# A change to a kernel

A Trainium2 kernel in raw Bass. Each change is traced through the code before it is run; then its result is given, and at the end why.

## The inputs

From the reference program:

~~~python
kernel_name = 'mk_seq_postln_d1_jaxref_r8_0b10b1'
~~~

The reference program's inputs, by name, type and shape:

~~~text
L0_attn_x: float32 [4, 1024, 128]
L0_attn_W_qkv: float32 [128, 3072]
L0_attn_W_f: float32 [64, 64]
L0_attn_b_f: float32 [64]
L0_attn_W_out: float32 [1024, 128]
L0_attn_b_out: float32 [128]
L0_ffn_W_exp: float32 [128, 512]
L0_ffn_b_exp: float32 [512]
L0_ffn_up_weights: float32 [9, 256, 2, 2]
L0_ffn_up_bias: float32 [512]
L0_ffn_down_weights: float32 [9, 256, 2, 2]
L0_ffn_W_con: float32 [512, 128]
L0_ffn_b_con: float32 [128]
L0_ffn_down_bias: float32 [128]
~~~

## The kernel

This version passes the check below. Parts that the changes do not touch are left out, as marked.

~~~python
import concourse.bass as bass
from concourse import mybir
from contextlib import ExitStack
def postln_linear_attention_butterfly_ffn_kernel(
    nc: bass.Bass,
    x: bass.AP,
    W_qkv: bass.AP,
    W_f: bass.AP,
    b_f: bass.AP,
    W_out: bass.AP,
    b_out: bass.AP,
    W_exp: bass.AP,
    b_exp: bass.AP,
    up_weights: bass.AP,
    up_bias: bass.AP,
    down_weights: bass.AP,
    W_con: bass.AP,
    b_con: bass.AP,
    down_bias: bass.AP,
    out: bass.AP,
):
    fp32 = mybir.dt.float32
    fp32r = mybir.dt.float32r
    ALU = mybir.AluOpType
    ACT = mybir.ActivationFunctionType
    BATCH, N, C = x.shape
    D = W_f.shape[0]
    HD = W_out.shape[0]
    HID = W_exp.shape[1]
    STAGES = up_weights.shape[0]
    PAIRS = HD // 128
    TILES = N // 128
    CH = 512
    CHUNKS = N // CH
    STEPS = CHUNKS * PAIRS
    QUADS = CH // 128
    QT = N // 4
    HT = HID // 128
    ALLCH = BATCH * CHUNKS
    SUMS = TILES - 1
    NORM_EPS = 1e-6
    LN_EPS = 1e-5
# ... lines 43 to 45 left out
    with ctx:
        def sb(name, shape, dt=fp32):
            return ctx.enter_context(nc.sbuf_tensor(name, shape, dt))
        def pb(name, shape):
            return ctx.enter_context(nc.psum_tensor(name, shape, fp32))
        def sem(name):
            return ctx.enter_context(nc.semaphore(name))
# ... lines 53 to 57 left out
        wup_h = sb("wup_h", [128, HID], fp32r)
        wup_l = sb("wup_l", [128, HID], fp32r)
# ... lines 60 to 76 left out
        bdn_col = sb("bdn_col", [128, 1])
# ... lines 78 to 104 left out
        x1T = sb("x1T", [128, BATCH * N])
        stats = sb("stats", [128, QUADS, 6])
        mean_var = sb("mean_var", [128, QUADS, 2])
        var_eps = sb("var_eps", [128, QUADS])
        rstd = sb("rstd", [128, QUADS])
        y_up = sb("y_up", [128, HID])
        y_bias = sb("y_bias", [1, HID])
        y_dn = sb("y_dn", [128, HID])
        coef_up = sb("coef_up", [128, 2 * HID])
        coef_dn = sb("coef_dn", [128, 2 * HID])
        term = sb("term", [128, 2, HID])
        bias_term = sb("bias_term", [1, 2, HID])
        coef_scratch = nc.dram_tensor("coef_scratch", [2, STAGES, 2 * HID], fp32, kind="Internal").ap()
        stats2 = sb("stats2", [128, QUADS, 6])
        mean_var2 = sb("mean_var2", [128, QUADS, 2])
        var_eps2 = sb("var_eps2", [128, QUADS])
        rstd2 = sb("rstd2", [128, QUADS])
        q_flat = q[:, :, :].rearrange("p a n -> p (a n)")
        wqkv_raw = q_flat[:, 0:3 * HD]
        wout_diag = q_flat[:, 3 * HD:5 * HD].rearrange("p (a h c) -> p a h c", a=PAIRS, h=2)
        wT = q_flat[:, 5 * HD:8 * HD]
        wcon_raw = attnT[:, :].rearrange("p (a c) -> p a c", a=HT)
        term_dve = [attnT[:, :], x1[:, :, :].rearrange("p t c -> p (t c)")]
        hid = [[k[:, 0, :], k[:, 1, :]], [kx[:, :], k_total[:, :]]]
        hid_h = [[k_h[:, 0, :], k_h[:, 1, :]],
                 [x_h[:, :, :].rearrange("p t c -> p (t c)"), x_l[:, :, :].rearrange("p t c -> p (t c)")]]
        hid_l = [[k_l[:, 0, :], k_l[:, 1, :]],
                 [wk_h[:, :], wk_l[:, :]]]
        def tile_of(pairs, i):
            return pairs[i // 2][:, (i % 2) * CH:(i % 2 + 1) * CH]
        yT = y_up[:, :]
        y_out = [term[:, r, :].rearrange("p (t c) -> p t c", t=QUADS) for r in range(2)]
        pz = pb("pz", [128, 2 * CH])
        pa = pb("pa", [128, 2 * CH])
        pq = pb("pq", [128, 2 * CH])
        pc = pb("pc", [128, CH])
        pd = pb("pd", [128, CH])
        ring = [pz[:, 0:CH], pz[:, CH:2 * CH], pq[:, 0:CH], pq[:, CH:2 * CH]]
        early_ring = [pz[:, 0:CH], pz[:, CH:2 * CH], pa[:, CH:2 * CH]]
        xT_banks = [pz[:, 0:CH], pd[:, :]]
        s_wk = [sem(f"k_weights_half_{n}_loaded") for n in range(2)]
        s_wq = sem("q_weights_loaded")
        s_wv = sem("v_weights_loaded")
        s_wf = sem("wf_loaded")
        s_wout = sem("wout_loaded")
        s_bf = sem("bf_loaded")
        s_bias = sem("biases_loaded")
        s_xs = sem("xs_loaded")
        s_xres = sem("xres_loaded")
        s_wffn = sem("ffn_weights_loaded")
# ... lines 155 to 194 left out
        s_rh = sem("recip_hi")
# ... lines 196 to 220 left out
        s_wuh = sem("wup_hi")
        s_wul = sem("wup_lo")
# ... lines 223 to 227 left out
        s_g = sem("hidden_gelu")
# ... lines 229 to 232 left out
        s_y = sem("yT_done")
        s_yt = sem("y_transposed")
        s_st2 = sem("stats2_done")
        s_mv2 = sem("mean_var2_done")
        s_ve2 = sem("var_eps2_done")
        s_rs2 = sem("rstd2_done")
        s_yo = sem("y_normalised")
        s_out = sem("out_stored")
        HALF_STEPS = STEPS // 2
        HID_POOL = HT - 1
        def wait_qn_lo(eng, b, a):
            eng.wait_ge(s_qnld if a % 2 else s_qnlp, b * HALF_STEPS + a // 2 + 1)
        FIRST = 1
        SLOTS = FIRST + PAIRS + 1
        PER_SLOT = 3
        EARLY_Q = PER_SLOT * (SLOTS - TILES)
        def spreads(s):
            return [2 * (s - FIRST), 2 * (s - FIRST) + 1] if FIRST <= s < FIRST + PAIRS else []
        def adds(s):
            return [2 * (s - FIRST - 1), 2 * (s - FIRST - 1) + 1] if FIRST < s <= FIRST + PAIRS else []
        def early_q(s):
            return range(PER_SLOT * (s - TILES), PER_SLOT * (s - TILES + 1)) if s >= TILES else []
        COPY_SLOT = FIRST + 5
        TURN_SLOT = TILES
        PART_SLOT = FIRST + 2
        PRE = 3
        PER_TURN = (STAGES - PRE) // (BATCH - 1)
        def q_bank(b, i):
            if isinstance(b, int):
                return ring[2 + i % 2]
            return ring[i % 2] if i < EARLY_Q else ring[i % 4]
        def first_q(s):
            return [2 * (s - 2), 2 * (s - 2) + 1] if s < TILES else [2 * (TILES - 2) + s - TILES]
        LAST_UP = {1: [0, 1], 2: [2, 3], 3: [4, 5], 4: [6], 5: [7], 8: [8], 9: [9]}
        LAST_DOWN = {6: [0, 1], 7: [2, 3]}
        block = ctx.enter_context(nc.Block())
        @block.sync
        def _(sp):
            def column(dst, src):
                sp.dma_start(dst, src.rearrange("(p o) -> p o", o=1)).then_inc(s_bias, 16)
            def weights(part, done):
                cols = slice(part * HD, (part + 1) * HD)
                sp.dma_start(wqkv_raw[:, cols], W_qkv[:, cols]).then_inc(done, 16)
# ... lines 276 to 286 left out
            for h in range(2):
                sp.dma_start(wout_diag[h * D:(h + 1) * D, :, h, :], wo[h, :, :, :]).then_inc(s_wout, 16)
            sp.dma_start(y_up[:, :], W_exp).then_inc(s_wffn, 16)
            sp.dma_start(y_bias[:, :], b_exp.rearrange("(a n) -> a n", a=1)).then_inc(s_wffn, 16)
            sp.dma_start(wcon_raw, W_con.rearrange("(a p) c -> p a c", p=128)).then_inc(s_wffn, 16)
            def reorder(way, st):
                w = [up_weights, down_weights][way][st, :, :, :]
                src = w.rearrange("(hi lo) i j -> lo hi (i j)", lo=1 << st)
                dst = coef_scratch[way, st, :].rearrange("(lo hi f) -> lo hi f", lo=1 << st, f=4)
                sp.dma_start(dst, src).then_inc(s_order, 16)
            def load_up(n):
                if n:
                    sp.wait_ge(s_up, 3 * n)
                    sp.wait_ge(s_ub, 3 * n)
                row = coef_scratch[0, n, :].rearrange("(o n) -> o n", o=1)
                sp.dma_start(coef_up[:, :], row.to_broadcast([128, 2 * HID])).then_inc(s_cu, 16)
            def load_down(n):
                if n:
                    sp.wait_ge(s_dn, 3 * n)
                row = coef_scratch[1, STAGES - 1 - n, :].rearrange("(o n) -> o n", o=1)
                sp.dma_start(coef_dn[:, :], row.to_broadcast([128, 2 * HID])).then_inc(s_cd, 16)
            def reorder_steps(first, end):
                for n in range(first, end):
                    reorder(0, n)
                    reorder(1, STAGES - 1 - n)
                sp.wait_ge(s_order, 32 * end)
# ... lines 313 to 324 left out
            def load_xs(b):
                sp.wait_ge(s_xTp, CHUNKS * b)
                sp.wait_ge(s_xh, b)
                sp.wait_ge(s_xl, b)
                sp.dma_start(xs[:, :, :], xs_view[b, :, :, :]).then_inc(s_xs, 16)
# ... lines 330 to 350 left out
        def _(pool):
# ... lines 352 to 369 left out
            def up_part(n, j):
                w = coef_up[:, :].rearrange("p (j i f) -> p i j f", i=2, f=2)
                y = y_up[:, :].rearrange("p (o j f) -> p o j f", o=1, f=2)
                if j < 2:
                    if j == 0:
                        pool.wait_ge(s_cu, 16 * (n + 1))
                    g.tensor_tensor(term[:, j, :].rearrange("p (i j) -> p i j", i=2), w[:, :, :, j],
                                    y[:, :, :, j].to_broadcast([128, 2, HID // 2]), ALU.mult).then_inc(s_up, 1)
                else:
                    pool.wait_ge(s_up, 3 * n + 2)
                    g.tensor_tensor(y_up[:, :], term[:, 0, :], term[:, 1, :], ALU.add).then_inc(s_up, 1)
                    pool.wait_ge(s_up, 3 * n + 3)
            def up_step(n):
                for j in range(3):
                    up_part(n, j)
            def down_step(n):
                w = coef_dn[:, :].rearrange("p (j i f) -> p i j f", i=2, f=2)
                y = y_dn[:, :].rearrange("p (i j o) -> p i j o", i=2, o=1)
                pool.wait_ge(s_cd, 16 * (n + 1))
                pool.wait_ge(s_dn, 3 * n)
                for i in range(2):
                    g.tensor_tensor(term[:, i, :].rearrange("p (j f) -> p j f", f=2), w[:, i, :, :],
                                    y[:, i, :, :].to_broadcast([128, HID // 2, 2]), ALU.mult).then_inc(s_dn, 1)
                pool.wait_ge(s_dn, 3 * n + 2)
                g.tensor_tensor(y_dn[:, :], term[:, 0, :], term[:, 1, :], ALU.add).then_inc(s_dn, 1)
                pool.wait_ge(s_dn, 3 * n + 3)
            def x_lo(b):
                pool.wait_ge(s_xh, b + 1)
                g.tensor_tensor(x_l[:, :, :], xs[:, :, :], x_h[:, :, :].bitcast(fp32), ALU.subtract).then_inc(s_xl, 1)
            def k_sum(b, s):
                if s == 0:
                    return
                pool.wait_ge(s_k, b * TILES + s + 1)
                if s == 1:
                    if not isinstance(b, int):
                        pool.wait_ge(s_kcol, b)
                    g.tensor_tensor(k_total[:, :], k[:, 0, :], k[:, 1, :], ALU.add).then_inc(s_ks, 1)
                else:
                    pool.wait_ge(s_ks, b * SUMS + s - 1)
                    g.tensor_tensor(k_total[:, :], k_total[:, :], k[:, s % 2, :], ALU.add).then_inc(s_ks, 1)
            def qn_lo(b, a):
                if a % 2:
                    return
                pool.wait_ge(s_qnh, b * STEPS + a + 1)
                g.tensor_tensor(qn_l[:, a % 4, :], qn[:, a % 2, :], qn_h[:, a % 4, :].bitcast(fp32),
                                ALU.subtract).then_inc(s_qnlp, 1)
            def ln_rstd(c, ve, rs, mv, s_in, s_mid, s_done):
                pool.wait_ge(s_in, QUADS * (c + 1))
                g.tensor_tensor(ve, mv, ln_eps[:, :].to_broadcast([128, QUADS]), ALU.add).then_inc(s_mid, 1)
                pool.wait_ge(s_mid, c + 1)
                g.tensor_tensor(rs, ve, minus_half[:, :].to_broadcast([128, QUADS]), ALU.pow).then_inc(s_done, 1)
            def rstd_1(c):
                ln_rstd(c, var_eps[:, :], rstd[:, :], mean_var[:, :, 1], s_mv, s_ve, s_rs)
            def rstd_2(c):
                ln_rstd(c, var_eps2[:, :], rstd2[:, :], mean_var2[:, :, 1], s_mv2, s_ve2, s_rs2)
            def hidden_lo(c, r, tiles):
                for i in tiles:
                    pool.wait_ge(s_gh, 2 * c + i // 2 + 1)
                    g.tensor_tensor(tile_of(hid_l[r], i), tile_of(hid[r], i), tile_of(hid_h[r], i).bitcast(fp32),
                                    ALU.subtract).then_inc(s_glp, 1)
            pool.wait_ge(s_wffn, 48)
            x_lo(0)
            up_step(0)
            parts = [(n, j) for n in range(1, PRE) for j in range(3)]
            for s in range(1, TILES):
                k_sum(0, s)
                if s >= 2:
                    up_part(*parts[s - 2])
            with pool.Fori(0, BATCH - 1) as b:
                x_lo(b + 1)
                n = PRE + PER_TURN * b
                for s in range(SLOTS):
                    if s <= FIRST:
# ... lines 443 to 451 left out
                rstd_1(CHUNKS * b + 1)
                for m in range(1, PER_TURN):
                    down_step(n + m)
                    up_step(n + m)
# ... lines 456 to 475 left out
            def turn(c, r):
                hidden_lo(c + 1, 1 - r, [0])
                rstd_2(c - 1)
                hidden_lo(c + 1, 1 - r, range(1, HID_POOL))
# ... lines 480 to 488 left out
        def _(pe):
            t = nc.tensor
            def product(dst, pairs, start, stop):
                for n, (lhsT, rhs) in enumerate(pairs):
                    last = t.matmul(dst, lhsT, rhs, start=start and n == 0, stop=stop and n == len(pairs) - 1)
                return last
            def split(dst, lhs, rhs, start=True, stop=True):
                (lh, ll), (rh, rl) = lhs, rhs
                return product(dst, [(lh, rh), (lh, rl), (ll, rh)], start, stop)
            def transpose_tiles(dst, src):
                for i in range(QUADS):
                    last = t.transpose(dst[:, i * 128:(i + 1) * 128], src(i), ident[:, :])
                return last
            def transpose_weights(grp, dst):
                pe.wait_ge([s_wq, s_wq, *s_wk, s_wv, s_wv][grp], 16)
                transpose_tiles(dst, lambda i: wqkv_raw[:, (grp * 4 + i) * 128:(grp * 4 + i + 1) * 128])\
                    .then_inc(s_wT, 1)
            def fold_wf(grp, dst):
                for i in range(4):
                    col = (grp * 4 + i) * 128
                    last = t.matmul(dst[:, i * 128:(i + 1) * 128], wT[:, col:col + 128], wf_diag[:, :],
                                    start=True, stop=True)
                last.then_inc(s_fold, 1)
            def transpose_x(n, banks):
                pe.wait_ge(s_xs, 16 * (n + 1))
                for half in range(2):
                    transpose_tiles(banks[half], lambda i: xs[:, 4 * half + i, :]).then_inc(s_xTp, 1)
            def project_k(b, s):
                if s % QUADS == 0:
                    pe.wait_ge(s_xTh, CHUNKS * b + s // QUADS + 1)
                    pe.wait_ge(s_xTl, CHUNKS * b + s // QUADS + 1)
                tok = slice(s * 128, (s + 1) * 128)
                for half in range(2):
                    if s:
                        pe.wait_ge(s_kb, b * 2 * TILES + 2 * (s - 1) + half + 1)
                    cols = slice(half * CH, (half + 1) * CH)
                    split(pz[:, cols], (xT_h[:, tok], xT_l[:, tok]), (wk_h[:, cols], wk_l[:, cols])).then_inc(s_kp, 1)
            def add_kx(b, s):
                pe.wait_ge(s_kh, b * TILES + s + 1)
# ... lines 528 to 556 left out
            def ksum(b):
                pe.wait_ge(s_kx, b + 1)
                pe.wait_ge(s_ks, SUMS * (b + 1))
                for p in range(PAIRS):
                    last = t.matmul(pa[:, p:p + 1], k_total[:, p * 128:(p + 1) * 128], ones[:, :],
                                    start=True, stop=True)
                last.then_inc(s_kcol, 1)
            def add_norm(b, p):
                if p == 0:
                    pe.wait_ge(s_kcm, b + 1)
                    if not isinstance(b, int):
                        pe.wait_ge(s_atc, CHUNKS * b)
                pe.wait_ge(s_q, b * STEPS + CHUNKS * (p + 1))
                for j in range(4):
                    last = t.matmul(pc[32 * j:32 * j + 32, 0:QT], ksum_cols[:, p, :],
                                    q[:, p, j * QT:(j + 1) * QT], start=p == 0, stop=p == PAIRS - 1)
                if p == PAIRS - 1:
                    last.then_inc(s_np, 1)
            def head_maps(b):
                pe.wait_ge(s_kx, b + 1)
                for p in range(PAIRS):
                    for h in range(2):
                        last = t.matmul(pa[h * D:(h + 1) * D, p * 128:(p + 1) * 128],
                                        kx[:, (2 * p + h) * D:(2 * p + h + 1) * D], vo[:, 2 * p + h, :],
                                        start=True, stop=True)
                last.then_inc(s_m, 1)
            def spread(b, a):
                c, p = a // PAIRS, a % PAIRS
                if p == 0:
                    pe.wait_ge(s_rp, 4 * b + 2 * c + 2)
                if a >= 2:
                    pe.wait_ge(s_qn, b * STEPS + a - 1)
                sel = select[:, 2 * p:2 * p + 2, :].rearrange("p h m -> p (h m)")
                t.matmul(pq[:, (a % 2) * CH:(a % 2 + 1) * CH], sel, recip_parts[:, c * CH:(c + 1) * CH],
                         start=True, stop=True).then_inc(s_rb, 1)
            def add_attn(b, a):
                c, p = a // PAIRS, a % PAIRS
                if a == 0:
                    pe.wait_ge(s_ml, b + 1)
                if a == PAIRS:
                    pe.wait_ge(s_atc, CHUNKS * b + 1)
                pe.wait_ge(s_qnh, b * STEPS + a + 1)
                wait_qn_lo(pe, b, a)
                split(pc[:, :], (m_h[:, p, :], m_l[:, p, :]), (qn_h[:, a % 4, :], qn_l[:, a % 4, :]),
                      p == 0, p == PAIRS - 1).then_inc(s_at, 1)
            def transpose_attn(c, dst):
                pe.wait_ge(s_atc, c + 1)
                transpose_tiles(dst, lambda i: attnT[:, i * 128:(i + 1) * 128]).then_inc(s_att, 1)
            def transpose_x1(c, dst):
                pe.wait_ge(s_x1, c + 1)
                transpose_tiles(dst, lambda i: x1[:, i, :]).then_inc(s_x1t, 1)
            pe.wait_ge(s_const, 2)
            transpose_weights(2, pz[:, 0:CH])
# ... lines 610 to 640 left out
            for s in range(2, TILES + 2):
# ... lines 642 to 645 left out
                if s == 2:
                    pe.wait_ge(s_wffn, 48)
                    transpose_tiles(pd, lambda i: wcon_raw[:, i, :]).then_inc(s_wct, 1)
                for i in first_q(s)[1:]:
                    project_q(0, i)
# ... lines 651 to 710 left out
            pe.wait_ge(s_dn, 3 * STAGES)
            transpose_tiles(pd, lambda i: y_dn[:, i * 128:(i + 1) * 128]).then_inc(s_wdt, 1)
            def up_tile(c, r, i, bank):
                if i == 0:
                    pe.wait_ge(s_fxh, c + 1)
                    pe.wait_ge(s_fxl, c + 1)
                cols = slice(i * 128, (i + 1) * 128)
                tok = slice(r * CH, (r + 1) * CH)
                split(bank, (wup_h[:, cols], wup_l[:, cols]), (xT_h[:, tok], xT_l[:, tok])).then_inc(s_h, 1)
            def up(c, r):
                for i in range(HT):
                    pe.wait_ge(s_g, HT * (c - 1) + i + 1)
                    up_tile(c, r, i, ring[i])
            def early_up(u):
                n = len(early_ring)
                if u == 0:
                    pe.wait_ge(s_bc, 2)
                    pe.wait_ge(s_wuh, 1)
                    pe.wait_ge(s_wul, 1)
                if u == 2:
                    pe.wait_ge(s_mh, BATCH)
                    pe.wait_ge(s_ml, BATCH)
                if u >= n:
                    pe.wait_ge(s_g, u - n + 1)
                up_tile(u // HT, u // HT % 2, u % HT, early_ring[u % n])
            def down_tile(c, r, i):
                last_one = isinstance(c, int) and c == ALLCH - 1
                bank = pa[:, CH:] if last_one else pa[:, 0:CH]
                if i == 0 and (not isinstance(c, int) or c) and not last_one:
                    pe.wait_ge(s_y, c)
                if last_one and i % 2:
                    pe.wait_ge(s_gld, c + i // 2 + 1)
                elif last_one:
                    pe.wait_ge(s_glp, HID_POOL * c + i // 2 + 1)
                elif i < HID_POOL:
                    pe.wait_ge(s_glp, HID_POOL * c + i + 1)
                else:
                    pe.wait_ge(s_gld, c + 1)
                last = split(bank, (wdn_h[:, i, :], wdn_l[:, i, :]),
                             (tile_of(hid_h[r], i), tile_of(hid_l[r], i)), i == 0, i == HT - 1)
                if i == HT - 1:
                    last.then_inc(s_dp, 1)
            def down(c, r):
                for i in range(HT):
                    down_tile(c, r, i)
            def transpose_y(c, bank=pd):
                pe.wait_ge(s_y, c + 1)
                if bank is pd and (not isinstance(c, int) or c):
                    pe.wait_ge(s_yo, c)
                transpose_tiles(bank, lambda i: yT[:, i * 128:(i + 1) * 128]).then_inc(s_yt, 1)
            for s in range(FIRST, SLOTS):
                ups = LAST_UP.get(s, [])
                for a in spreads(s):
                    spread(last_b, a)
                if s == COPY_SLOT:
                    pe.wait_ge(s_wdh, 1)
                    pe.wait_ge(s_wdl, 1)
                    transpose_attn(ALLCH - 2, pd)
                for u in ups[:1]:
                    early_up(u)
                for a in adds(s)[:1]:
                    add_attn(last_b, a)
                for u in ups[1:]:
                    early_up(u)
                for i in LAST_DOWN.get(s, []):
                    down_tile(0, 0, i)
                for a in adds(s)[1:]:
                    add_attn(last_b, a)
            early_up(10)
            pe.wait_ge(s_qn, BATCH * STEPS)
            transpose_attn(ALLCH - 1, pq[:, 0:CH])
            transpose_x1(ALLCH - 2, pc)
            early_up(11)
            down_tile(1, 1, 0)
            down_tile(1, 1, 1)
            transpose_y(0)
            down_tile(1, 1, 2)
            down_tile(1, 1, 3)
            pe.wait_ge(s_x1c, ALLCH - 1)
            transpose_x1(ALLCH - 1, pc)
            pe.wait_ge(s_g, HT * 3 - 2)
            with t.Fori(1, ALLCH // 2 - 1) as i:
                for r in range(2):
                    c = 2 * i + r
                    up(c + 1, 1 - r)
                    transpose_y(c - 1)
                    down(c, r)
            up(ALLCH - 1, 1)
            transpose_y(ALLCH - 3)
            down(ALLCH - 2, 0)
            down(ALLCH - 1, 1)
            transpose_y(ALLCH - 2, pc)
            pe.wait_ge(s_g, HT * ALLCH)
            transpose_y(ALLCH - 1, pz)
        @block.scalar
        def _(act):
            a_ = nc.scalar
            act.wait_ge(s_wfz, 1)
            for h in range(2):
                act.dma_start(wf_diag[h * D:(h + 1) * D, h * D:(h + 1) * D], W_f).then_inc(s_wf, 16)
            a_.activation(warm[0:D, :], wf_diag[0:D, D:D + 1], ACT.Copy)
            def hi(dst, src, done):
                a_.activation(dst, src, ACT.Copy).then_inc(done, 1)
            def wT_copy(n, grp, bank):
                act.wait_ge(s_wT, n)
                a_.activation(wT[:, grp * CH:(grp + 1) * CH], bank, ACT.Copy).then_inc(s_wTa, 1)
            def xT_hi(b, c, bank):
                act.wait_ge(s_xTp, CHUNKS * b + c + 1)
                hi(xT_h[:, c * CH:(c + 1) * CH], bank, s_xTh)
            def x_hi(b):
                hi(x_h[:, :, :], xs[:, :, :], s_xh)
            def k_relu(b, s):
                act.wait_ge(s_kb, b * 2 * TILES + 2 * s + 2)
                kt = k[:, s % 2, :]
                a_.activation(kt, kt, ACT.Relu).then_inc(s_k, 1)
            def k_hi(b, s):
                if s >= 2:
                    act.wait_ge(s_kxt, b * TILES + s - 1)
                act.wait_ge(s_k, b * TILES + s + 1)
                hi(k_h[:, s % 2, :], k[:, s % 2, :], s_kh)
            def kx_copy(b):
                act.wait_ge(s_kxt, TILES * (b + 1))
                a_.activation(kx[:, :], pa[:, :], ACT.Copy).then_inc(s_kx, 1)
            def q_relu(b, i):
                p, c = i // CHUNKS, i % CHUNKS
                act.wait_ge(s_qp, b * STEPS + i + 1)
                if not isinstance(b, int):
                    act.wait_ge(s_qn, (b - 1) * STEPS + c * PAIRS + p + 1)
                a_.activation(q[:, p, c * CH:(c + 1) * CH], q_bank(b, i), ACT.Relu, bias=bf_col[:, :])\
                    .then_inc(s_q, 1)
            def qn_hi(b, a):
                act.wait_ge(s_qn, b * STEPS + a + 1)
                if a >= 4:
                    act.wait_ge(s_at, b * STEPS + a - 3)
                hi(qn_h[:, a % 4, :], qn[:, a % 2, :], s_qnh)
            def attn_copy(c):
                act.wait_ge(s_at, PAIRS * (c + 1))
                a_.activation(attnT[:, :], pc[:, :], ACT.Identity, bias=bout_col[:, :]).then_inc(s_atc, 1)
            def tokens(c):
                return x1T[:, c * CH:(c + 1) * CH] if isinstance(c, int) else x1T[:, bass.ds(c * CH, CH)]
            def x1T_copy(c, bank):
                act.wait_ge(s_x1t, c + 1)
                a_.activation(tokens(c), bank, ACT.Copy).then_inc(s_x1c, 1)
            def m_hi(b):
                act.wait_ge(s_m, b + 1)
                hi(m_h[:, :, :].rearrange("p a c -> p (a c)"), pa[:, :], s_mh)
            def norm_eps(b):
                act.wait_ge(s_np, b + 1)
                a_.activation(recip[:, :], pc[:, 0:QT], ACT.Copy, bias=NORM_EPS).then_inc(s_ne, 1)
            def recip_hi(b):
                act.wait_ge(s_r, b + 1)
                hi(recip_h[:, :], recip[:, :], s_rh)
# ... lines 863 to 885 left out
            for s in range(2, TILES + 2):
# ... lines 887 to 891 left out
                if s == 2:
                    act.wait_ge(s_wct, 1)
                    a_.activation(y_dn[:, :], pd[:, :], ACT.Copy).then_inc(s_wcc, 1)
                for i in first_q(s)[1:]:
                    q_relu(0, i)
                if s == 4:
                    act.wait_ge(s_row, 2)
                    hi(select[:, :, :], row_head[:, :].rearrange("p (h o) -> p h o", o=1)
                       .to_broadcast([128, 16, D]), s_sel)
                    a_.activation(part_b[:, :], row_part[:, :], ACT.Copy, scale=-1.0).then_inc(s_part, 1)
                    a_.activation(recip_parts[:, :].rearrange("p (a c) -> p a c", c=128),
                                  ident[:, :].rearrange("p (o c) -> p o c", o=1).to_broadcast([128, N // 128, 128]),
                                  ACT.Copy, scale=0.0).then_inc(s_part, 1)
            kx_copy(0)
            q_relu(0, STEPS - 2)
            q_relu(0, STEPS - 1)
            act.wait_ge(s_bias, 16 * (3 + HT))
            with a_.Fori(0, BATCH - 1) as b:
                xT_hi(b + 1, 0, xT_banks[0])
                norm_eps(b)
                xT_hi(b + 1, 1, xT_banks[1])
                x_hi(b + 1)
                m_hi(b)
                recip_hi(b)
                for s in range(SLOTS):
                    if s == COPY_SLOT:
                        attn_copy(CHUNKS * b)
                    if s < TILES:
                        k_relu(b + 1, s)
                    for a in spreads(s)[:1]:
                        qn_hi(b, a)
                    if s < TILES:
                        k_hi(b + 1, s)
                    for i in early_q(s)[:1]:
                        q_relu(b + 1, i)
                    for a in spreads(s)[1:]:
                        qn_hi(b, a)
                    for i in early_q(s)[1:]:
                        q_relu(b + 1, i)
                kx_copy(b + 1)
                attn_copy(CHUNKS * b + 1)
                for i in range(EARLY_Q, STEPS):
                    q_relu(b + 1, i)
                    if i == EARLY_Q:
                        x1T_copy(CHUNKS * b, pd[:, :])
                    if i == STEPS - 2:
                        x1T_copy(CHUNKS * b + 1, pd[:, :])
            last_b = BATCH - 1
            def gelu_tile(c, r, i, bank):
                act.wait_ge(s_h, HT * c + i + 1)
                if i == 0 and (not isinstance(c, int) or c >= 2):
                    act.wait_ge(s_glp, HID_POOL * (c - 1))
                    act.wait_ge(s_gld, c - 1)
                a_.activation(tile_of(hid[r], i), bank, ACT.Gelu, bias=bup_col[:, i:i + 1]).then_inc(s_g, 1)
                if i % 2:
                    act.wait_ge(s_g, HT * c + i + 1)
                    if i == 1 and (not isinstance(c, int) or c >= 2):
                        act.wait_ge(s_dp, c - 1)
                    hi(hid_h[r][i // 2], hid[r][i // 2], s_gh)
            def gelu(c, r):
                for i in range(HT):
                    gelu_tile(c, r, i, ring[i])
            def early_gelu(u):
                gelu_tile(u // HT, u // HT % 2, u % HT, early_ring[u % len(early_ring)])
            norm_eps(last_b)
            act.wait_ge(s_up, 3 * STAGES)
            hi(wup_h[:, :], y_up[:, :], s_wuh)
            recip_hi(last_b)
            m_hi(last_b)
            act.wait_ge(s_wdt, 1)
            hi(wdn_h[:, :, :].rearrange("p a c -> p (a c)"), pd[:, :], s_wdh)
            a_.activation(warm[0:D, :], wf_diag[0:D, D:D + 1], ACT.Gelu)
            act.wait_ge(s_bc, 2)
            for s in range(FIRST, SLOTS):
                for a in spreads(s):
                    qn_hi(last_b, a)
                if s == COPY_SLOT - 1:
                    attn_copy(ALLCH - 2)
                for u in LAST_UP.get(s, []):
                    early_gelu(u)
            attn_copy(ALLCH - 1)
            early_gelu(10)
            x1T_copy(ALLCH - 2, pc[:, :])
            early_gelu(11)
            x1T_copy(ALLCH - 1, pc[:, :])
            with a_.Fori(1, ALLCH // 2 - 1) as i:
                for r in range(2):
# ... lines 979 to 981 left out
        def _(dve):
            v = nc.vector
            def lo(dst, src, high, done):
                v.tensor_tensor(dst, src, high.bitcast(fp32), ALU.subtract).then_inc(done, 1)
            def wT_copy(n, grp, bank):
                dve.wait_ge(s_wT, n)
                v.tensor_copy(wT[:, grp * CH:(grp + 1) * CH], bank).then_inc(s_wTd, 1)
            def xT_lo(b, c, bank):
                dve.wait_ge(s_xTh, CHUNKS * b + c + 1)
                cols = slice(c * CH, (c + 1) * CH)
                lo(xT_l[:, cols], bank, xT_h[:, cols], s_xTl)
            def k_bias(b, s):
                for half in range(2):
# ... lines 995 to 1002 left out
                    v.tensor_tensor(k[:, s % 2, cols].rearrange("p (h d) -> p h d", d=D),
                                    pz[:, cols].rearrange("p (h d) -> p h d", d=D),
                                    bf_row[:, :].rearrange("p (o d) -> p o d", o=1).to_broadcast([128, CH // D, D]),
                                    ALU.add).then_inc(s_kb, 1)
            def k_lo(b, s):
                dve.wait_ge(s_kh, b * TILES + s + 1)
                lo(k_l[:, s % 2, :], k[:, s % 2, :], k_h[:, s % 2, :], s_kl)
            def normalise_q(b, a):
                c, p = a // PAIRS, a % PAIRS
                dve.wait_ge(s_rb, b * STEPS + a + 1)
                if a >= 2:
                    wait_qn_lo(dve, b, a - 2)
                v.tensor_tensor(qn[:, a % 2, :], q[:, p, c * CH:(c + 1) * CH], pq[:, (a % 2) * CH:(a % 2 + 1) * CH],
                                ALU.mult).then_inc(s_qn, 1)
            def qn_lo(b, a):
                dve.wait_ge(s_qnh, b * STEPS + a + 1)
                lo(qn_l[:, a % 4, :], qn[:, a % 2, :], qn_h[:, a % 4, :], s_qnld)
            def add_x(b, c, bank):
                n = CHUNKS * b + c
                dve.wait_ge(s_att, n + 1)
                dve.wait_ge(s_xres, 16 * (b + 1))
                if c:
                    dve.wait_ge(s_x1t, n)
                v.tensor_tensor(x1[:, :, :], bank.rearrange("p (t c) -> p t c", t=QUADS),
                                x_res[:, c * QUADS:(c + 1) * QUADS, :], ALU.add).then_inc(s_x1p, 1)
            def norm_stats_1(b, c):
                n = CHUNKS * b + c
                dve.wait_ge(s_x1p, n + 1)
                for i in range(QUADS):
                    v.bn_stats(stats[:, i, :], x1[:, i, :]).then_inc(s_st, 1)
                dve.wait_ge(s_st, QUADS * (n + 1))
                v.memset(scratch[:, :], 0.0)
                for i in range(QUADS):
                    v.bn_aggr(mean_var[:, i, :], stats[:, i, :]).then_inc(s_mv, 1)
            def layer_norm_1(b, c, bank):
                add_x(b, c, bank)
                norm_stats_1(b, c)
            def layer_norm_1_end(b, c):
                dve.wait_ge(s_rs, CHUNKS * b + c + 1)
                for i in range(QUADS):
                    ins = v.tensor_scalar(x1[:, i, :], x1[:, i, :], mean_var[:, i, 0:1], rstd[:, i:i + 1],
                                          ALU.subtract, ALU.mult)
                ins.then_inc(s_x1, 1)
            def bias_step(n):
                w = coef_up[0:1, :].rearrange("p (j i f) -> p i j f", i=2, f=2)
                y = y_bias[:, :].rearrange("p (o j f) -> p o j f", o=1, f=2)
                dve.wait_ge(s_cu, 16 * (n + 1))
                for f in range(2):
                    v.tensor_tensor(bias_term[:, f, :].rearrange("p (i j) -> p i j", i=2), w[:, :, :, f],
                                    y[:, :, :, f].to_broadcast([1, 2, HID // 2]), ALU.mult).then_inc(s_ub, 1)
                dve.wait_ge(s_ub, 3 * n + 2)
                v.tensor_tensor(y_bias[:, :], bias_term[:, 0, :], bias_term[:, 1, :], ALU.add).then_inc(s_ub, 1)
                dve.wait_ge(s_ub, 3 * n + 3)
            def down_step(n):
                w = coef_dn[:, :].rearrange("p (j i f) -> p i j f", i=2, f=2)
                y = y_dn[:, :].rearrange("p (i j o) -> p i j o", i=2, o=1)
                dve.wait_ge(s_wcc, 1)
                dve.wait_ge(s_cd, 16 * (n + 1))
                for i in range(2):
                    v.tensor_tensor(term_dve[i].rearrange("p (j f) -> p j f", f=2), w[:, i, :, :],
                                    y[:, i, :, :].to_broadcast([128, HID // 2, 2]), ALU.mult).then_inc(s_dn, 1)
                dve.wait_ge(s_dn, 3 * n + 2)
                v.tensor_tensor(y_dn[:, :], term_dve[0], term_dve[1], ALU.add).then_inc(s_dn, 1)
                dve.wait_ge(s_dn, 3 * n + 3)
            def m_lo(b):
                dve.wait_ge(s_mh, b + 1)
                lo(m_l[:, :, :].rearrange("p a c -> p (a c)"), pa[:, :],
                   m_h[:, :, :].rearrange("p a c -> p (a c)"), s_ml)
            def ksum_mask(b):
                dve.wait_ge(s_kcol, b + 1)
                v.tensor_tensor(ksum_cols[:, :, :], head_mask[:, :, :],
                                pa[:, 0:PAIRS].rearrange("p (a o) -> p a o", o=1).to_broadcast([128, PAIRS, 32]),
                                ALU.mult).then_inc(s_kcm, 1)
            def reciprocal(b):
                dve.wait_ge(s_ne, b + 1)
                v.reciprocal(recip[:, :], recip[:, :]).then_inc(s_r, 1)
            def recip_split(b, c):
                dve.wait_ge(s_rh, b + 1)
                for j in range(2 * c, 2 * c + 2):
                    rows = slice(32 * j, 32 * j + 32)
                    v.scalar_tensor_tensor(recip_parts[rows, j * QT:(j + 1) * QT], recip_h[rows, :].bitcast(fp32),
                                           part_b[rows, :], recip[rows, :], ALU.mult, ALU.add).then_inc(s_rp, 1)
            v.memset(wout_diag, 0.0).then_inc(s_zero, 1)
            wT_copy(2, 3, pz[:, CH:])
# ... lines 1087 to 1114 left out
            for s in range(2, TILES + 1):
# ... lines 1116 to 1118 left out
                if s % 2 == 0 and s // 2 < PRE:
                    bias_step(s // 2 - 1)
                if s % 2 and s // 2 < PRE:
                    down_step(s // 2 - 1)
            bias_step(PRE - 1)
            down_step(PRE - 1)
            dve.wait_ge(s_const, 7)
            ksum_mask(0)
            dve.wait_ge(s_part, 2)
            with v.Fori(0, BATCH - 1) as b:
                xT_lo(b + 1, 0, xT_banks[0])
                reciprocal(b)
                for s in range(SLOTS):
# ... lines 1132 to 1134 left out
                        qn_lo(b, a)
                    if s == 0:
                        recip_split(b, 0)
                    for a in spreads(s)[:1]:
                        normalise_q(b, a)
                    if s == FIRST:
                        m_lo(b)
                    if 1 <= s <= TILES:
                        k_lo(b + 1, s - 1)
                    for a in spreads(s)[1:]:
                        normalise_q(b, a)
                    if s == FIRST + 1:
                        xT_lo(b + 1, 1, xT_banks[1])
                    if s == PART_SLOT:
                        recip_split(b, 1)
                    if s == TURN_SLOT:
                        layer_norm_1(b, 0, pd[:, :])
                layer_norm_1_end(b, 0)
                ksum_mask(b + 1)
                layer_norm_1(b, 1, pd[:, :])
                bias_step(PRE + PER_TURN * b)
                layer_norm_1_end(b, 1)
                for n in range(1, PER_TURN):
                    bias_step(PRE + PER_TURN * b + n)
            last_b = BATCH - 1
            def tokens(c):
                return x1T[:, c * CH:(c + 1) * CH] if isinstance(c, int) else x1T[:, bass.ds(c * CH, CH)]
            def split_x1(c, r):
                cols = slice(r * CH, (r + 1) * CH)
                dve.wait_ge(s_x1c, c + 1)
                if not isinstance(c, int) or c >= 2:
                    dve.wait_ge(s_h, HT * (c - 1))
                else:
                    dve.wait_ge(s_qp, BATCH * STEPS)
                v.tensor_copy(xT_h[:, cols], tokens(c)).then_inc(s_fxh, 1)
                dve.wait_ge(s_fxh, c + 1)
                lo(xT_l[:, cols], tokens(c), xT_h[:, cols], s_fxl)
            def hidden_lo_tile(c, r, i):
                dve.wait_ge(s_gh, 2 * c + i // 2 + 1)
                lo(tile_of(hid_l[r], i), tile_of(hid[r], i), tile_of(hid_h[r], i), s_gld)
            def hidden_lo(c, r):
                hidden_lo_tile(c, r, HT - 1)
            def residual(c, bank=pa[:, 0:CH]):
                dve.wait_ge(s_dp, c + 1)
                v.scalar_tensor_tensor(yT, bank, bdn_col[:, :], tokens(c), ALU.add, ALU.add).then_inc(s_y, 1)
            def layer_norm_2(c, bank=pd):
                dve.wait_ge(s_yt, c + 1)
                for i in range(QUADS):
                    v.bn_stats(stats2[:, i, :], bank[:, i * 128:(i + 1) * 128]).then_inc(s_st2, 1)
                dve.wait_ge(s_st2, QUADS * (c + 1))
                v.memset(scratch[:, :], 0.0)
                for i in range(QUADS):
                    v.bn_aggr(mean_var2[:, i, :], stats2[:, i, :]).then_inc(s_mv2, 1)
            def layer_norm_2_end(c, r, bank=pd):
                dve.wait_ge(s_rs2, c + 1)
                if not isinstance(c, int):
                    dve.wait_ge(s_out, 16 * c)
                elif c >= 2:
                    dve.wait_ge(s_out, 16 * (c - 1))
                for i in range(QUADS):
                    ins = v.tensor_scalar(y_out[r][:, i, :], bank[:, i * 128:(i + 1) * 128],
                                          mean_var2[:, i, 0:1], rstd2[:, i:i + 1], ALU.subtract, ALU.mult)
                ins.then_inc(s_yo, 1)
            reciprocal(last_b)
            split_x1(0, 0)
            v.tensor_tensor(bdn_col[:, :], bcon_col[:, :], bdn_raw[:, :], ALU.add).then_inc(s_bc, 1)
            dve.wait_ge(s_bT, 1)
            v.tensor_tensor(bup_col[:, :], bup_raw[:, :], pz[:, 0:HT], ALU.add).then_inc(s_bc, 1)
            dve.wait_ge(s_wuh, 1)
            lo(wup_l[:, :], y_up[:, :], wup_h[:, :], s_wul)
            recip_split(last_b, 0)
            for s in range(FIRST, SLOTS):
                for a in spreads(s - 1)[1:]:
                    qn_lo(last_b, a)
                for a in spreads(s):
                    normalise_q(last_b, a)
                if s == FIRST:
                    m_lo(last_b)
                    split_x1(1, 1)
                if s == FIRST + 1:
                    dve.wait_ge(s_wdh, 1)
                    lo(wdn_l[:, :, :].rearrange("p a c -> p (a c)"), pd[:, :],
                       wdn_h[:, :, :].rearrange("p a c -> p (a c)"), s_wdl)
                if s == PART_SLOT:
                    recip_split(last_b, 1)
                    hidden_lo(0, 0)
                if s == 4:
                    split_x1(2, 0)
                if s == 6:
                    hidden_lo(1, 1)
                if s == 7:
                    split_x1(3, 1)
                    add_x(last_b, 0, pd[:, :])
                    norm_stats_1(last_b, 0)
                if s == 8:
                    residual(0)
            layer_norm_1_end(last_b, 0)
            layer_norm_1(last_b, 1, pq[:, 0:CH])
            layer_norm_2(0)
            layer_norm_1_end(last_b, 1)
            hidden_lo(2, 0)
            residual(1)
            layer_norm_2_end(0, 0)
            with v.Fori(1, ALLCH // 2 - 1) as i:
                for r in range(2):
                    c = 2 * i + r
                    split_x1(c + 2, r)
                    layer_norm_2(c - 1)
                    hidden_lo(c + 1, 1 - r)
                    residual(c)
                    layer_norm_2_end(c - 1, 1 - r)
            layer_norm_2(ALLCH - 3)
            hidden_lo_tile(ALLCH - 1, 1, 1)
            layer_norm_2_end(ALLCH - 3, 1)
            hidden_lo_tile(ALLCH - 1, 1, 3)
            residual(ALLCH - 2)
            layer_norm_2(ALLCH - 2, pc)
            residual(ALLCH - 1, pa[:, CH:])
            layer_norm_2_end(ALLCH - 2, 0, pc)
            layer_norm_2(ALLCH - 1, pz)
            layer_norm_2_end(ALLCH - 1, 1, pz)
_INS = ['L0_attn_x', 'L0_attn_W_qkv', 'L0_attn_W_f', 'L0_attn_b_f', 'L0_attn_W_out', 'L0_attn_b_out',
        'L0_ffn_W_exp', 'L0_ffn_b_exp', 'L0_ffn_up_weights', 'L0_ffn_up_bias', 'L0_ffn_down_weights',
        'L0_ffn_W_con', 'L0_ffn_b_con', 'L0_ffn_down_bias']
def kernel(**inputs):
    import numpy as _np
    import concourse.bacc as _bacc
    from concourse import mybir as _mybir
    from concourse.bass_utils import run_bass_kernel_spmd as _run
    nc = _bacc.Bacc("TRN2", target_bir_lowering=False, num_devices=1)
    arrays, args = {}, []
    for name in _INS:
        a = _np.ascontiguousarray(inputs[name])
        arrays[f"in_{name}_dram"] = a
        args.append(nc.dram_tensor(f"in_{name}_dram", a.shape, _mybir.dt.from_np(a.dtype), kind="ExternalInput").ap())
    shape = inputs['L0_attn_x'].shape
    args.append(nc.dram_tensor("out_0_dram", shape, _mybir.dt.from_np(_np.dtype('float32')), kind="ExternalOutput").ap())
    postln_linear_attention_butterfly_ffn_kernel(nc, *args)
    r = _run(nc, [arrays], core_ids=[0])
    return r.results[0]["out_0_dram"]
~~~

## The check

Each version is built for the chip and then run in the instruction-level simulator with its race detector on. The run must end, and the outputs must be finite and agree with the reference within bounds. A version can fail by a data race, a semaphore race, a deadlock, NaN or inf, wrong values, a read of memory that it has not written, or a refusal by the build. The simulator fills memory that was never written with NaN and refuses most reads of bytes that still belong to an earlier tile.

## Change 1, to the kernel above

~~~diff
--- before.py
+++ after.py
@@ -133,6 +133,7 @@
         def tile_of(pairs, i):
             return pairs[i // 2][:, (i % 2) * CH:(i % 2 + 1) * CH]
         yT = y_up[:, :]
+        yT_last = y_dn[:, :]
         y_out = [term[:, r, :].rearrange("p (t c) -> p t c", t=QUADS) for r in range(2)]
         pz = pb("pz", [128, 2 * CH])
         pa = pb("pa", [128, 2 * CH])
@@ -753,11 +754,11 @@
             def down(c, r):
                 for i in range(HT):
                     down_tile(c, r, i)
-            def transpose_y(c, bank=pd):
+            def transpose_y(c, bank=pd, src=yT):
                 pe.wait_ge(s_y, c + 1)
                 if bank is pd and (not isinstance(c, int) or c):
                     pe.wait_ge(s_yo, c)
-                transpose_tiles(bank, lambda i: yT[:, i * 128:(i + 1) * 128]).then_inc(s_yt, 1)
+                transpose_tiles(bank, lambda i: src[:, i * 128:(i + 1) * 128]).then_inc(s_yt, 1)
             for s in range(FIRST, SLOTS):
                 ups = LAST_UP.get(s, [])
                 for a in spreads(s):
@@ -798,10 +799,11 @@
             up(ALLCH - 1, 1)
             transpose_y(ALLCH - 3)
             down(ALLCH - 2, 0)
-            down(ALLCH - 1, 1)
-            transpose_y(ALLCH - 2, pc)
-            pe.wait_ge(s_g, HT * ALLCH)
-            transpose_y(ALLCH - 1, pz)
+            for i in range(HT):
+                down_tile(ALLCH - 1, 1, i)
+                if i == 1:
+                    transpose_y(ALLCH - 2, pc)
+            transpose_y(ALLCH - 1, pz, yT_last)
         @block.scalar
         def _(act):
             a_ = nc.scalar
@@ -911,8 +913,8 @@
                 norm_eps(b)
                 xT_hi(b + 1, 1, xT_banks[1])
                 x_hi(b + 1)
+                recip_hi(b)
                 m_hi(b)
-                recip_hi(b)
                 for s in range(SLOTS):
                     if s == COPY_SLOT:
                         attn_copy(CHUNKS * b)
@@ -954,9 +956,9 @@
             def early_gelu(u):
                 gelu_tile(u // HT, u // HT % 2, u % HT, early_ring[u % len(early_ring)])
             norm_eps(last_b)
+            recip_hi(last_b)
             act.wait_ge(s_up, 3 * STAGES)
             hi(wup_h[:, :], y_up[:, :], s_wuh)
-            recip_hi(last_b)
             m_hi(last_b)
             act.wait_ge(s_wdt, 1)
             hi(wdn_h[:, :, :].rearrange("p a c -> p (a c)"), pd[:, :], s_wdh)
@@ -1150,9 +1152,9 @@
                     if s == TURN_SLOT:
                         layer_norm_1(b, 0, pd[:, :])
                 layer_norm_1_end(b, 0)
+                bias_step(PRE + PER_TURN * b)
                 ksum_mask(b + 1)
                 layer_norm_1(b, 1, pd[:, :])
-                bias_step(PRE + PER_TURN * b)
                 layer_norm_1_end(b, 1)
                 for n in range(1, PER_TURN):
                     bias_step(PRE + PER_TURN * b + n)
@@ -1174,9 +1176,9 @@
                 lo(tile_of(hid_l[r], i), tile_of(hid[r], i), tile_of(hid_h[r], i), s_gld)
             def hidden_lo(c, r):
                 hidden_lo_tile(c, r, HT - 1)
-            def residual(c, bank=pa[:, 0:CH]):
+            def residual(c, bank=pa[:, 0:CH], dst=yT):
                 dve.wait_ge(s_dp, c + 1)
-                v.scalar_tensor_tensor(yT, bank, bdn_col[:, :], tokens(c), ALU.add, ALU.add).then_inc(s_y, 1)
+                v.scalar_tensor_tensor(dst, bank, bdn_col[:, :], tokens(c), ALU.add, ALU.add).then_inc(s_y, 1)
             def layer_norm_2(c, bank=pd):
                 dve.wait_ge(s_yt, c + 1)
                 for i in range(QUADS):
@@ -1196,13 +1198,13 @@
                                           mean_var2[:, i, 0:1], rstd2[:, i:i + 1], ALU.subtract, ALU.mult)
                 ins.then_inc(s_yo, 1)
             reciprocal(last_b)
-            split_x1(0, 0)
             v.tensor_tensor(bdn_col[:, :], bcon_col[:, :], bdn_raw[:, :], ALU.add).then_inc(s_bc, 1)
+            recip_split(last_b, 0)
+            dve.wait_ge(s_wuh, 1)
+            lo(wup_l[:, :], y_up[:, :], wup_h[:, :], s_wul)
             dve.wait_ge(s_bT, 1)
             v.tensor_tensor(bup_col[:, :], bup_raw[:, :], pz[:, 0:HT], ALU.add).then_inc(s_bc, 1)
-            dve.wait_ge(s_wuh, 1)
-            lo(wup_l[:, :], y_up[:, :], wup_h[:, :], s_wul)
-            recip_split(last_b, 0)
+            split_x1(0, 0)
             for s in range(FIRST, SLOTS):
                 for a in spreads(s - 1)[1:]:
                     qn_lo(last_b, a)
@@ -1245,13 +1247,13 @@
                     layer_norm_2_end(c - 1, 1 - r)
             layer_norm_2(ALLCH - 3)
             hidden_lo_tile(ALLCH - 1, 1, 1)
-            layer_norm_2_end(ALLCH - 3, 1)
             hidden_lo_tile(ALLCH - 1, 1, 3)
             residual(ALLCH - 2)
+            layer_norm_2_end(ALLCH - 3, 1)
             layer_norm_2(ALLCH - 2, pc)
-            residual(ALLCH - 1, pa[:, CH:])
+            residual(ALLCH - 1, pa[:, CH:], yT_last)
+            layer_norm_2(ALLCH - 1, pz)
             layer_norm_2_end(ALLCH - 2, 0, pc)
-            layer_norm_2(ALLCH - 1, pz)
             layer_norm_2_end(ALLCH - 1, 1, pz)
 _INS = ['L0_attn_x', 'L0_attn_W_qkv', 'L0_attn_W_f', 'L0_attn_b_f', 'L0_attn_W_out', 'L0_attn_b_out',
         'L0_ffn_W_exp', 'L0_ffn_b_exp', 'L0_ffn_up_weights', 'L0_ffn_up_bias', 'L0_ffn_down_weights',
~~~

### Trace

1. Hunks in order.
 - New name `yT_last = y_dn[:, :]`, SBUF [128, HID].
 - PE `transpose_y` gains `src`.
 - PE tail: `transpose_y(ALLCH - 2, pc)` moves between tiles 1 and 2 of the last down; `pe.wait_ge(s_g, HT * ALLCH)` goes; the last transpose reads `y_dn` into `pz`.
 - ACT loop: `recip_hi(b)` before `m_hi(b)` (`recip_h`, `s_r`, `s_rh`; `pa`, `s_m`, `s_mh`).
 - ACT tail: `recip_hi(last_b)` ahead of the `s_up` wait and `wup_h`.
 - DVE loop: first `bias_step` ahead of `ksum_mask(b + 1)` (`s_cu`, `s_ub`, `s_kcol`, `s_kcm`).
 - DVE `residual` gains `dst`.
 - DVE prologue of the last phase: `split_x1(0, 0)` moved last, `recip_split(last_b, 0)` moved up, `wup_l` before `bup_col`.
 - DVE tail: `layer_norm_2_end(ALLCH - 3, 1)` after `residual(ALLCH - 2)`; `layer_norm_2(ALLCH - 1, pz)` ahead of `layer_norm_2_end(ALLCH - 2, 0, pc)` (`stats2`, `mean_var2`, `rstd2`, `s_mv2`, `s_rs2`).

2. `y_dn` as a residual target. Who touched it last? The butterfly steps wrote it; PE waits `s_dn` at `3 * STAGES`, transposes it and raises `s_wdt`; ACT waits `s_wdt`, writes `wdn_h` and raises `s_wdh`; DVE waits `s_wdh` at `s == FIRST + 1`. So the DVE write in `residual(ALLCH - 1, pa[:, CH:], yT_last)` comes after that read. The same instruction raises `s_y` to ALLCH, and `transpose_y(ALLCH - 1, pz, yT_last)` waits for exactly that count. The operand is fp32 SBUF [128, 512], as `yT` was. Closed.

3. Removed `s_g` wait. Can PE overwrite bank `pz[:, 0:CH]` while the last Gelu reads it? `s_y >= ALLCH` needs `residual(ALLCH - 1)`, which needs `s_dp >= ALLCH`. The last down waits on `s_glp` and `s_gld` for all four tiles, each behind `s_gh` of 2*(ALLCH-1)+1 or +2. Those counts come from ACT after Gelu tiles 1 and 3, and ACT is strict FIFO. The chain covers the bank read.

4. Early `transpose_y(ALLCH - 2, pc)`. It waits `s_y >= ALLCH - 1`. DVE reaches `residual(ALLCH - 2)` after `hidden_lo_tile(ALLCH - 1, 1, 3)`, which needs `s_gh` at 2*(ALLCH-1)+2. ACT gets there from `s_h` of the last up, already issued on PE, and from `s_dp >= ALLCH - 2`. `residual(ALLCH - 2)` needs `s_dp >= ALLCH - 1`, raised by `down(ALLCH - 2, 0)`, also earlier on PE. No cycle in the printed lines. The residual reads `pa[:, 0:CH]`, while PE's open accumulation is in `pa[:, CH:]`, another bank, and the transpose goes to `pc`, a third. The transpose's bit clearing therefore cannot touch the open group: the Trainium skill's PSUM page confines it to one bank.

5. `yT` reuse by `residual(ALLCH - 2)`: the previous reader is `transpose_y(ALLCH - 3)`. DVE has waited `s_yt >= ALLCH - 2` in `layer_norm_2(ALLCH - 3)`. Ordered.

6. ACT loop swap. `recip_hi(b)` waits `s_r >= b + 1`; DVE's `reciprocal(b)` needs `s_ne` and, before it, `xT_lo` on `s_xTh`, both raised earlier by ACT. `m_hi` still precedes every `k_hi` on ACT. No printed wait makes `reciprocal` depend on `s_mh`. In the tail, `reciprocal(last_b)` is DVE's first item after the loop, so `recip_hi(last_b)` can be met before `s_up`.

7. `bias_step` in the DVE loop, b = 0: n = PRE = 3, waits `s_cu >= 64`. `load_up(3)` needs `s_up >= 9` and `s_ub >= 9`; `bias_step(2)` ran before the loop. For a middle b the previous turn's last step supplies the count. Whether SP places that load behind something later than `ksum_mask(b + 1)` lies in left-out lines, so this stays undecided. The buffers are disjoint: `y_bias`, `bias_term` against `ksum_cols`, `pa`.

8. DVE prologue. `s_bc` still gets two increments, and both precede DVE's need for anything from early up. `recip_split(last_b, 0)` waits `s_rh`, raised by ACT in step 6 before its `s_up` wait. Is an earlier spread still reading `recip_parts`? Every spread of the previous batch was waited through `s_rb` in `normalise_q`. `split_x1(0, 0)` keeps its own waits on `s_x1c` and `s_qp`, and `early_up(0)` needs its `s_fxh` and `s_fxl`. `bup_col` reads `pz[:, 0:HT]` after `s_bT`, and PE's next printed write there waits `s_bc >= 2`. Nothing found.

9. DVE tail, chunk ALLCH-3. `layer_norm_2(ALLCH - 3)` fills `mean_var2`; `layer_norm_2_end(ALLCH - 3, 1)` reads it before `layer_norm_2(ALLCH - 2, pc)` refills it. `pd` has no new writer between, as the two later transposes go to `pc` and `pz`. In order.

10. DVE tail, last two chunks. `mean_var2` and `rstd2` have one copy each. The new order is:
 - `layer_norm_2(ALLCH - 2, pc)` writes `mean_var2`, `s_mv2` = 4*(ALLCH-1);
 - `residual(ALLCH - 1, ...)`;
 - `layer_norm_2(ALLCH - 1, pz)` writes all four `mean_var2[:, i, :]` again, `s_mv2` = 4*ALLCH;
 - `layer_norm_2_end(ALLCH - 2, 0, pc)` reads `mean_var2[:, i, 0:1]` and `rstd2[:, i:i + 1]`.
 Does anything keep chunk ALLCH-2's values? No second buffer is named; the subtraction uses the means of chunk ALLCH-1 on every schedule.

11. The same place against Pool. `rstd_2(c)` waits `s_in` at QUADS*(c+1), reads `mean_var2[:, :, 1]`, then waits its own `s_mid` and writes `rstd2`. For c = ALLCH-1 it is released by `s_mv2 >= 4*ALLCH`, raised before DVE's `layer_norm_2_end(ALLCH - 2, 0, pc)` reads `rstd2`. Does Pool wait for that reader? `ln_rstd` holds no wait on `s_yo`, and DVE's wait on Pool is only `s_rs2 >= ALLCH - 1`, met by the previous chunk. Pool's write of `rstd2` and DVE's four reads are thus unordered. The old order had `layer_norm_2_end(ALLCH - 2, ...)` ahead of the last `bn_aggr`, so `s_mv2` carried the order.

12. A second unordered pair: Pool's `rstd_2(ALLCH - 2)` reads `mean_var2[:, :, 1]`, and the DVE `bn_aggr` of chunk ALLCH-1 overwrites it with waits on `s_yt` and `s_st2` only. The wait on `s_rs2` that used to stand between now comes afterwards. Pool's tail is partly left out, so step 11, which rests on `ln_rstd`, is the firmer pair.

13. Weighing. The new `y_dn` target, the dropped `s_g` wait and the moved transpose close. The hoisted last `layer_norm_2` breaks single-buffered statistics: the means of the wrong chunk are certain, but the race detector meets the unordered `rstd2` or `mean_var2` accesses during the run, before any comparison. A data race is the forecast, with wrong values behind it.

Verdict before the run: it fails with a data race (chance of passing: 2 in 100).

### Result

The version failed with a data race.

~~~text
RaceCondition: Single-core race (core 0)
WRITE(mean_var2) without proper synchronization with prior op READ(mean_var2) which is Pool instruction #177, but this WRITE is only synchronized with Pool instructions through #176.
Prior Instruction I-516 :  PL TensorTensor wait:S[mean_var2_done]>=28 out=[dt.float32@var_eps2_set:[[4, 128], [1, 4]]] in=[dt.float32@mean_var2_set+1:[[8, 128], [2, 4]], dt.float32@ln_eps_set:[[1, 128], [0, 4]]] op=AluOpType.add  update:S[var_eps2_done]++1
Current Instruction I-3293 : DVE BNStatsAggregate out=[dt.float32@mean_var2_set:[[8, 128], [1, 2]]] in=[dt.float32@stats2_set:[[24, 128], [1, 6]]]  update:S[mean_var2_done]++1
~~~

## Trying a fix

Step 12 found it. Pool #177, waiting `mean_var2_done` >= 28, is `rstd_2(ALLCH - 2)` with ALLCH = 8; DVE I-3293 is chunk 7's `bn_aggr`. Restoring the DVE `s_rs2` wait and chunk 6's reads before that refill also cures steps 10 and 11.

~~~diff
--- before.py
+++ after.py
@@ -1253,6 +1253,6 @@
             layer_norm_2(ALLCH - 2, pc)
             residual(ALLCH - 1, pa[:, CH:], yT_last)
+            layer_norm_2_end(ALLCH - 2, 0, pc)
             layer_norm_2(ALLCH - 1, pz)
-            layer_norm_2_end(ALLCH - 2, 0, pc)
             layer_norm_2_end(ALLCH - 1, 1, pz)
 _INS = ['L0_attn_x', 'L0_attn_W_qkv', 'L0_attn_W_f', 'L0_attn_b_f', 'L0_attn_W_out', 'L0_attn_b_out',
~~~

DVE now waits `s_rs2 >= 7` and normalises chunk 6 before chunk 7's `bn_aggr`. Pool has then read `mean_var2` and written `rstd2`, and its next pass waits for `s_mv2 >= 32`, raised after DVE's reads. No count or buffer size changes. The last `residual` into `y_dn` and the transpose into `pz` may still hide a fault, but their printed waits order both. Left-out Pool and SP tails remain a small risk. Chance of passing: 93 in 100.

The patched version passed the check.

The pass confirms that restoring the order of the last two chunks cures the reported race; the patched version was not run on a chip. It gives up one part of the change, the last chunk's statistics ahead of `layer_norm_2_end(ALLCH - 2, 0, pc)`. The other hunks stayed in and passed together, none tested alone. The `rstd2` race of step 11 was never reported by itself, so its cure rests on the code.

## Why change 1 failed

The deciding rule comes from the code and the message: a single-copy buffer may be rewritten only after a wait that follows its reader on the other engine. The waits on `s_yt` and `s_st2` do not follow Pool's read of chunk ALLCH-2's variances.

Before the change, `dve.wait_ge(s_rs2, c + 1)` in `layer_norm_2_end(ALLCH - 2, 0, pc)` protected these lines, because `s_rs2` rises only after Pool's read of the variances.

A chip could be harmed too (not run): by DVE's own order, chunk 6 would be normalised with chunk 7's means on every schedule, besides the race on Pool's variances.

The trace in hindsight. The forecast before the run was right. Step 12 names the reported pair; step 11 had been called "the firmer pair", but the message shows that the `mean_var2` pair was met first. Steps 10, 11 and 12 hold by the code, though the wrong means of step 10 and the `rstd2` race of step 11 were not run to a report. The patched version has neither, since chunk ALLCH-2 is normalised before the last chunk's statistics are written. Step 7 rested on left-out SP lines and stayed open; the patched version's pass shows no deadlock there in the simulator.

To carry over. When one chunk's statistics are computed before the previous chunk's normalisation is issued, check each single-copy buffer (`stats2`, `mean_var2`, `var_eps2`, `rstd2`) for readers on both engines, and check which wait moved behind the overwrite.
